# A change to a kernel

A Trainium2 kernel in raw Bass for eight cores. Each change is traced through the code before it is run; then its result is given, and at the end why.

## The inputs

From the reference program:

~~~python
kernel_name = 'mk_perceiver_d1_seqx_r2_5f099f'
~~~

The reference program's inputs, by name, type and shape, before any split over the cores:

~~~text
x: float32 [32, 64, 512]
ctx_512: float32 [32, 512, 256]
L0_xattn_Wq: float32 [512, 512]
L0_xattn_bq: float32 [512]
L0_xattn_Wk: float32 [256, 512]
L0_xattn_bk: float32 [512]
L0_xattn_Wv: float32 [256, 512]
L0_xattn_bv: float32 [512]
L0_attn_Wq: float32 [512, 512]
L0_attn_bq: float32 [512]
L0_attn_gq: float32 [512]
L0_attn_betaq: float32 [512]
L0_attn_Wk: float32 [512, 512]
L0_attn_bk: float32 [512]
L0_attn_gk: float32 [512]
L0_attn_betak: float32 [512]
L0_attn_Wv: float32 [512, 512]
L0_attn_bv: float32 [512]
L0_attn_gv: float32 [512]
L0_attn_betav: float32 [512]
L0_attn_Wfq: float32 [512, 512]
L0_attn_bfq: float32 [512]
L0_attn_Wfk: float32 [512, 512]
L0_attn_bfk: float32 [512]
L0_attn_ga: float32 [512]
L0_attn_ba: float32 [512]
L0_attn_W1: float32 [512, 2048]
L0_attn_b1: float32 [2048]
L0_attn_W2: float32 [2048, 512]
L0_attn_b2: float32 [512]
L0_ffn_gate_w: float32 [512, 8]
L0_ffn_experts: float32 [8, 512, 512]
~~~

## The kernel

This version passes the check below. Parts that the changes do not touch are left out, as marked.

~~~python
import concourse.bass as bass
from concourse import mybir
from contextlib import ExitStack
CORES = 8
B, NQ, D = 32, 64, 512
BC = B // CORES
NK, KD = 512, 256
H, DH = 16, 32
MLP = 2048
E, SLOTS = 8, 8
P = 128
TOK = BC * NQ
T = TOK // P
BPT = P // NQ
DC, CC, KC = D // P, KD // P, NK // P
# ... lines 16 to 22 left out
UNIT = 1024
STAGES, RING = 8, 8
LAG = 3
U_XQ, U_XK, U_XV, U_Q, U_K, U_V, U_FQ, U_FK, U_MLP = 0, 2, 3, 4, 6, 8, 10, 12, 14
# ... lines 27 to 35 left out
U_EXP = U_MLP + 2 * MLP_UNITS
GATHERED = 5
DENSE = E - GATHERED
U_GATHERED = U_EXP + 2 * DENSE
# ... lines 40 to 49 left out
for _name, _width in [("ident", P), ("block_mask", KVW), ("off_batch", TOK), ("head_of_row", H), ("row_to_feature", P),
# ... lines 51 to 57 left out
COLS = ["x_bq", "x_bk", "bfq", "bfk"]
# ... lines 59 to 63 left out
LOADED = list(range(U_FQ)) + [U_FK, U_FK + 1, U_FQ, U_FQ + 1] + list(range(U_MLP, U_GATHERED))
SPLIT = [u for u in LOADED if u not in NATIVE]
RINGED = [u for u in SPLIT if u not in BORROWED]
FINISHED = list(range(U_FQ)) + [U_FQ, U_FQ + 1, U_FK, U_FK + 1] + list(range(U_MLP, U_GATHERED))
# ... lines 68 to 76 left out
def splittable(done):
    if done < U_W1[EARLY]:
        return max(STAGES + done, STAGES + U_FK + 1)
    return max(u for u in range(U_GATHERED) if all(freed_by(v) <= done for v in SPLIT if v <= u))
def split_upto(u):
    return SPLIT[:SPLIT.index(u) + 1]
def stage_slot(n):
    return n % STAGES
def in_stage(u):
    return stage_slot(SPLIT.index(u))
def second_half(j):
    return stage_slot(len(SPLIT) + j)
def build(nc, d, out):
# ... lines 90 to 95 left out
    AX = mybir.AxisListType.X
    PARTS = ((0, 0), (0, 1), (1, 0))
    ctx = ExitStack()
    with ctx:
        def sb(name, shape, dt=fp32):
            return ctx.enter_context(nc.sbuf_tensor(name, shape, dt))
        def sem(name):
            return ctx.enter_context(nc.semaphore(name))
# ... lines 104 to 108 left out
        col = {n: cols[:, i * DC:(i + 1) * DC] for i, n in enumerate(COLS)}
# ... lines 110 to 119 left out
        stage = sb("stage", [P, STAGES, UNIT])
        ring = sb("ring", [P, RING, 2, UNIT], f32r)
        xT = sb("xT", [P, 2, DC, TOK], f32r)
        G_SLOTS = 4
        gT = sb("gT", [P, G_SLOTS, 2, 2, TOK], f32r)
        oT = sb("oT", [P, 2, CC, TOK], f32r)
        qT = sb("qT", [P, 2, DC, TOK], f32r)
        kT = sb("kT", [P, 2, DC, TOK], f32r)
        bk_pair = sb("bk_pair", [P, DC, 2], f32r)
# ... lines 129 to 136 left out
        def place(width):
            at[0] += width
            return area[:, at[0] - width:at[0]]
        qn = place(W).rearrange("p (t f) -> p t f", t=T)
        pqT = qn.rearrange("p t f -> p (t f)").rearrange("p (c q) -> p c q", c=DC)
        kv = place(BC * DC * KVW)
        kn = kv[:, 0:W].rearrange("p (t f) -> p t f", t=T)
        kv = kv.rearrange("p (b c w) -> p b c w", b=BC, c=DC)
        sv = place(T * DC * KVW).rearrange("p (t c w) -> p t c w", t=T, c=DC)
        g32 = place(W).rearrange("p (s f q) -> p s f q", s=2, f=2)
        DENSE_PRODUCTS = DENSE * T
        KEPT = DENSE_PRODUCTS - 4
        kept = area[:, 0:KEPT * D].rearrange("p (n f) -> p n f", n=KEPT)
        held = area[:, KEPT * D:KEPT * D + PARTED * UNIT].rearrange("p (j k f) -> p j k f", j=PARTED, k=2)
        tail_at = KEPT * D + PARTED * UNIT
        wonT = area[:, tail_at:tail_at + 2 * T * P].rearrange("p (g t r) -> p g t r", g=2, t=T)
        routedT = area[:, tail_at + 2 * T * P:tail_at + 2 * T * P + DC * T * ROUTED].rearrange("p (k r) -> p k r", k=DC)
        assert tail_at + 2 * T * P + DC * T * ROUTED <= at[0]
        pk = place(W).rearrange("p (t f) -> p t f", t=T)
        y = pk
        on = place(W).rearrange("p (t f) -> p t f", t=T)
        wcode = on[:, 0, 0:T * P].rearrange("p (t s) -> p t s", t=T)
        wgate = on[:, 1, 0:T * P].rearrange("p (t s) -> p t s", t=T)
        lm = place(TOK)
        picks = lm[:, 0:T * P]
        s0kv = place(BC * DC * HC).rearrange("p (b c h) -> p b c h", b=BC, c=DC)
        gates_t = place(P)
        aT = sb("aT", [P, CC * TOK])
        o32 = aT[:, :].rearrange("p (t c) -> p t c", t=T)
# ... lines 166 to 172 stand in the diff
        probe = sb("probe", [P, DC, BC])
        pm = sb("pm", [P, T, DC, DH])
        phi0 = sb("phi0", [P, DC])
        zero_key = sb("zero_key", [P, DC, HC])
        lneg = sb("lneg", [P, T, 2])
        lsm = sb("lsm", [P, T, 4])
        s0in = sb("s0in", [P, T, BPT * DC])
        den = sb("den", [P, T, DC, HC])
        gates = sb("gates", [P, R])
        top_v = sb("top_v", [P, BPT, SLOTS])
        top_i = sb("top_i", [P, BPT, SLOTS], u32)
        top_f = sb("top_f", [P, BS])
        best = sb("best", [P, 2, T])
        spare = probs[:, :, :].rearrange("p t k -> p (t k)")
        chosen = spare[:, 0:T * ROUTED].rearrange("p (t r) -> p t r", t=T)
        won = spare[:, T * ROUTED:T * ROUTED + 2 * T * P].rearrange("p (g t r) -> p g t r", g=2, t=T)
        raw_T = xn.rearrange("p t (c q) -> p t c q", c=DC)
        spare_T = pT[:, :, :, :].rearrange("p t k q -> p (t k q)")
        routed = (spare_T[:, 0:D], spare_T[:, D:D + WIDTH])
        def native(u):
            return (g32.rearrange("p s f q -> p (s f q)"), spare, spare_T)[U_W1.index(u)]
        def half(u, w):
            if u in BORROWED:
                return (qT, kT)[u - U_EXP][:, w].rearrange("p c q -> p (c q)")
            return ring[:, slot_of(u), w, :]
        gate_of = sb("gate_of", [P, R])
        NORMS = ["x", "x1", "q", "k", "v", "o", "y"]
        bn = {n: sb("bn_" + n, [P, T, 6]) for n in NORMS}
        mv = {n: sb("mv_" + n, [P, T, 2]) for n in NORMS}
        var_eps = {n: sb("var_eps_" + n, [P, T]) for n in NORMS}
        rstd = {n: sb("rstd_" + n, [P, T]) for n in NORMS}
        banks = ctx.enter_context(nc.psum_tensor("banks", [P, 8, 512], fp32))
        col_inv = banks[:, 1, 2 * R:3 * R]
        row_sum = banks[:, 1, 3 * R:3 * R + T]
        XT_BANKS = {"x": (2, 3), "x1": (2, 3), "o": (6, 4), "y": (6, 7)}
        XT_NTH = {"x": 0, "x1": 1, "o": 2, "y": 3}
        GATE_BANK = 0
        RAW_BANK = 1
        S0_BANKS = (3, 5)
        XQ_BANKS, XK_BANKS = (0, 1, 6, 7), slice(0, 2)
        Q_BANKS, K_BANKS, V_BANKS = (0, 4), (1, 5), (6, 2)
        QT_BANKS, KT_BANKS = (7, 3), (0, 4)
        LOGIT_BANKS, FK_BANKS = QT_BANKS, K_BANKS
        FQ_BANKS = (5, 4)
        KV_PAIRS = ((0, 6), (2, 4))
        ND_PAIRS = (0, 2)
        ON_BANKS = (7, 5)
        H1_BANKS = (0, 1, 7, 5)
        EXPERT_BANKS = (4, 5, 6, 7)
        GATHER_BANKS, ROUTED_BANKS, WON_BANK = (0, 2), (3, 0), 1
        SCATTERS = [(0, 0, PIECES), (1, 0, PIECES // 2), (1, PIECES // 2, PIECES)]
        def piece(n):
            return slice(n * WIDTH, (n + 1) * WIDTH)
        def scattered(t, a, b):
            return banks[:, t * PIECES + a:t * PIECES + b, 0:WIDTH]
        def bank(k):
            return banks[:, k, :]
        def two_banks(k):
            return banks[:, k:k + 2, 0:2 * KVW].rearrange("p a (k w) -> p a k w", k=2)
        def split(ap, n):
            return ap.rearrange("p (a b) -> p a b", a=n)
        def bc(ap, n, shape):
            return ap.unsqueeze(n).broadcast_to(shape)
        def chunks(ap):
            return split(ap, 2)
        def logits_of(t):
            b = bank(LOGIT_BANKS[t])
            return b[:, 0:P], b[:, P:P + 1]
        def scores_of(t):
            b = bank(LOGIT_BANKS[t])
            return b[:, 2 * P:2 * P + H], b[:, 3 * P:3 * P + BPT * DC]
        def q_bank(f):
            return bank(XQ_BANKS[f])[:, 0:TOK]
        def tile_cols(t):
            return slice(t * P, (t + 1) * P)
        in_x = [sem(f"in_x{t}") for t in range(T)]
        in_ident, in_const, in_cols, in_rows, in_bias = (
            sem(n) for n in ("in_ident", "in_const", "in_cols", "in_rows", "in_bias"))
# ... lines 251 to 257 stand in the diff
        mv_ready = {n: sem("mv_ready_" + n) for n in NORMS}
        rstd_ready = {n: sem("rstd_ready_" + n) for n in NORMS}
        norm_ready = {n: sem("norm_ready_" + n) for n in NORMS}
        dve_chain, pool_chain = sem("dve_chain"), sem("pool_chain")
        zeroed, idle_ready = sem("zeroed"), sem("idle_ready")
        bias_high, bias_ready, vec_high, vec_pairs = (sem(n) for n in ("bias_high", "bias_ready", "vec_high", "vec_pairs"))
        gs_mm, raw_mm, raw_ready, mean_ready = (sem(n) for n in ("gs_mm", "raw_mm", "raw_ready", "mean_ready"))
        xn_added, res_ready = [sem(f"xn_added{t}") for t in range(T)], sem("res_ready")
        xT_mm, xT_hi, xT_lo = sem("xT_mm"), sem("xT_hi"), sem("xT_lo")
        qT_hi, qT_lo = sem("qT_hi"), sem("qT_lo")
        aT_ready, s0_mm, s0_ready = sem("aT_ready"), sem("s0_mm"), sem("s0_ready")
        sc_mm, abias_ready, probs_ready, rl_ready = (sem(n) for n in ("sc_mm", "abias_ready", "probs_ready", "rl_ready"))
        pT_mm, pT_ready, pv_mm, o_ready = (sem(n) for n in ("pT_mm", "pT_ready", "pv_mm", "o_ready"))
        oT_mm, oT_hi, oT_lo = sem("oT_mm"), sem("oT_hi"), sem("oT_lo")
        x1_ready, x2_ready = sem("x1_ready"), sem("x2_ready")
        QT_mm, QT_hi, QT_lo = sem("QT_mm"), sem("QT_hi"), sem("QT_lo")
        KT_mm, KT_hi, KT_lo = sem("KT_mm"), sem("KT_hi"), sem("KT_lo")
        ones_set, zero_done = sem("ones_set"), sem("zero_done")
        tanh_0, tanh_q, pq_ready = sem("tanh_0"), sem("tanh_q"), sem("pq_ready")
        tanh_k, pk_ready = sem("tanh_k"), sem("pk_ready")
        pm_ready, lg_mm, lm_ready, exp_ready = sem("pm_ready"), sem("lg_mm"), sem("lm_ready"), sem("exp_ready")
        score_ready, ex_mm, a32_ready = sem("score_ready"), sem("ex_mm"), sem("a32_ready")
        kv_mm, kv_block, kv_ready, nd_mm = sem("kv_mm"), sem("kv_block"), sem("kv_ready"), sem("nd_mm")
        g_raw, g_ready = sem("g_raw"), sem("g_ready")
        gl_mm, gates_ready = sem("gl_mm"), sem("gates_ready")
        cs_mm, sink_done, gates_mm, picks_ready, picks_mm = (
            sem(n) for n in ("cs_mm", "sink_done", "gates_mm", "picks_ready", "picks_mm"))
        kept_ready, added, x3_ready, out_done = (sem(n) for n in ("kept_ready", "added", "x3_ready", "out_done"))
        in_gathered = [sem(f"in_gathered{i}") for i in range(2)]
        won_zeroed, chosen_ready, won_ready, won_mm, wonT_ready = (
            sem(n) for n in ("won_zeroed", "chosen_ready", "won_ready", "won_mm", "wonT_ready"))
        gather_mm, routedT_ready, routed_mm, routed_ready, scatter_mm = (
            sem(n) for n in ("gather_mm", "routedT_ready", "routed_mm", "routed_ready", "scatter_mm"))
        def wait_low(eng, u):
# ... lines 292 to 298 stand in the diff
            else:
                eng.wait_ge(in_unit[in_stage(u)], 16 * (SPLIT.index(u) // STAGES + 1))
        NTH = {"x_v": 1, "q": 2, "k": 3, "v": 4, "fk": 5, "w2": 6, "experts": 7}
        LAST_UNIT = {"x_v": U_XV, "q": U_Q + 1, "k": U_K + 1, "v": U_V + 1, "fk": U_FK + 1, "w2": U_EXP - 1}
        def wait_tile(eng, n, t):
            if t == 0:
                eng.wait_ge(tile0_mm, NTH[n])
            else:
                eng.wait_ge(unit_mm, finished(LAST_UNIT[n]))
        def whole(i, j):
            if i == 0:
                return rows[:, 2 * j:2 * j + 2, :] if j < WHOLE else held[:, j - WHOLE]
            return split(stage[:, second_half(j), :], 2)
        def wait_expert(eng, e, t):
            if t == 0:
                eng.wait_ge(tile0_mm, NTH["experts"] + e)
            else:
                eng.wait_ge(unit_mm, U_EXP + 2 * (e + 1))
        def low(eng, u):
            wait_high(eng, u)
            return eng.tensor_tensor(half(u, 1), stage[:, in_stage(u), :], half(u, 0).bitcast(fp32), ALU.subtract)
        block = ctx.enter_context(nc.Block())
        @block.sync
        def _(sp):
            def unit(u):
                if u in NATIVE:
                    if u == U_W1[0]:
                        sp.wait_ge(pT_mm, T)
                        sp.wait_ge(pv_mm, T)
                    sp.dma_start(native(u), d["weights"][u]).then_inc(in_native, 16)
                else:
# ... lines 330 to 332 left out
                    sp.dma_start(stage[:, in_stage(u), :], d["weights"][u]).then_inc(in_unit[in_stage(u)], 16)
# ... lines 334 to 342 left out
            for t in range(T):
                part = slice(t * HALF // T, (t + 1) * HALF // T)
# ... lines 345 to 357 left out
            for j in range(GATHERED):
                sp.dma_start(whole(0, j), d["weights"][U_GATHERED + j].rearrange("p (k f) -> p k f", k=2))\
                    .then_inc(in_gathered[0], 16)
            for j in range(GATHERED):
                wait_low(sp, SPLIT[len(SPLIT) + j - STAGES])
                sp.dma_start(whole(1, j), d["weights"][U_GATHERED + GATHERED + j].rearrange("p (k f) -> p k f", k=2))\
                    .then_inc(in_gathered[1], 16)
            for n, (t, a, b) in enumerate(SCATTERS):
                part = slice(a * WIDTH, b * WIDTH)
                sp.wait_ge(x3_ready, n + 1)
                sp.dma_start(out[t][:, part], res[:, t, part]).then_inc(out_done, 16)
            sp.wait_ge(out_done, 16 * len(SCATTERS))
        @block.gpsimd
        def _(pool):
            count = [0]
            def edge(ins):
                ins.then_inc(pool_chain, 1)
                count[0] += 1
                return count[0]
            def rsqrt(n, t):
                pool.wait_ge(mv_ready[n], t + 1)
                v = edge(pool.tensor_scalar(var_eps[n][:, t:t + 1], mv[n][:, t, 1:2], LN_EPS, None, ALU.add))
                pool.wait_ge(pool_chain, v)
                pool.tensor_tensor(rstd[n][:, t:t + 1], var_eps[n][:, t:t + 1], minus_half[:, :], ALU.pow)\
                    .then_inc(rstd_ready[n], 1)
            done = [0]
            def lows(upto):
                for u in split_upto(upto)[done[0]:]:
                    if u in POOL_UNITS:
                        low(pool, u).then_inc(lo_pool, 1)
                done[0] = len(split_upto(upto))
            def add_norm(t):
                pool.wait_ge(norm_ready["x1"], t + 1)
                pool.tensor_tensor(res[:, t, :], res[:, t, :], xn[:, t, :], ALU.add).then_inc(xn_added[t], 1)
            v = edge(pool.memset(minus_half[:, :], -0.5))
            pool.memset(pm[:, :, :, :], 0.0).then_inc(zeroed, 1)
# ... lines 394 to 399 stand in the diff
            rsqrt("x1", 1)
            pool.wait_ge(pv_mm, T)
            pool.memset(sv[:, :, :, P:KVW], 1.0).then_inc(ones_set, 1)
            def residual(t):
                pool.wait_ge(norm_ready["o"], t + 1)
                pool.wait_ge(xn_added[t], 1)
                pool.tensor_tensor(res[:, t, :], res[:, t, :], on[:, t, :], ALU.add).then_inc(res_ready, 1)
            rsqrt("q", 0)
            lows(8)
            rsqrt("k", 0)
            lows(9)
            rsqrt("q", 1)
            lows(12)
            rsqrt("k", 1)
            lows(10)
            rsqrt("v", 0)
            lows(11)
            rsqrt("v", 1)
            add_norm(1)
            lows(U_W1[3])
            lows(U_W1[3] + 1)
            rsqrt("o", 0)
            lows(U_W1[3] + 3)
            rsqrt("o", 1)
            residual(0)
            residual(1)
            pool.wait_ge(unit_mm, finished(U_W1[EARLY - 1]))
            pool.memset(won, 0.0).then_inc(won_zeroed, 1)
            lows(U_EXP - 1)
            for t in range(T):
                rsqrt("y", t)
        @block.scalar
# ... lines 432 to 438 stand in the diff
                        act.wait_ge(unit_mm, finished(freed_by(u)))
                    act.copy(half(u, 0), stage[:, in_stage(u), :]).then_inc(hi_split, 1)
                done[0] = max(done[0], len(upto))
            def high_halves(dst, t, bk, mm, nth, ready):
                act.wait_ge(mm, nth)
                for i in range(2):
                    act.copy(dst[:, 0, 2 * i:2 * i + 2, tile_cols(t)], split(bank(bk), DC)[:, 2 * i:2 * i + 2, :])\
# ... lines 446 to 457 stand in the diff
                    f = 2 * u + o
                    act.activation(qT[:, 0, f, :], q_bank(f), ACT.Identity,
                                   bias=col["x_bq"][:, f:f + 1]).then_inc(qT_hi, 1)
            act.activation(phi0[:, :], col["bfk"], ACT.Tanh).then_inc(tanh_0, 1)
            act.wait_ge(unit_mm, U_XK + 1)
            act.copy(aT, banks[:, XK_BANKS, 0:TOK]).then_inc(aT_ready, 1)
            def cross_probs(t):
                act.wait_ge(abias_ready, t + 1)
                act.activation(probs[:, t, :], bank(6 + t), ACT.Exp, bias=abias[:, t:t + 1],
                               accum_out=lsum[:, t:t + 1]).then_inc(probs_ready, 1)
            def probs_copy(t):
                act.wait_ge(pT_mm, t + 1)
                act.copy(pT[:, t], split(bank(2 + t), KC)).then_inc(pT_ready, 1)
            def attended_copy(t):
                act.wait_ge(pv_mm, t + 1)
                act.wait_ge(rl_ready, t + 1)
                act.activation(o32[:, t, :], bank(t)[:, 0:KD], ACT.Copy, scale=rl[:, t:t + 1]).then_inc(o_ready, 1)
            def attended_high(t):
                act.wait_ge(oT_mm, t + 1)
                act.copy(oT[:, 0, :, tile_cols(t)], split(bank(2 + t)[:, 0:CC * P], CC)).then_inc(oT_hi, 1)
            highs(3)
            cross_probs(0)
            act.wait_ge(in_const, 16)
            act.copy(ones_r[:, :], c["ones"])
            probs_copy(0)
            cross_probs(1)
            act.wait_ge(in_bias, 16 * QUADS)
            for i in range(2):
                act.activation(bias[:, i * D:(i + 1) * D], bias_raw[:, i * D:(i + 1) * D], ACT.Copy, scale=c["bias_sign"])\
# ... lines 487 to 490 left out
            highs(6)
# ... lines 492 to 494 left out
            highs(8)
            norm_high("x1", 1)
            highs(9)
            def queries_high(t):
                high_halves(qT, t, QT_BANKS[t], QT_mm, t + 1, QT_hi)
# ... lines 500 to 509 left out
            def query_features(u):
                act.wait_ge(unit_mm, finished(U_FQ + u))
                halves = chunks(bank(FQ_BANKS[u]))
                for o in range(2):
                    f = 2 * u + o
                    ins = act.activation(halves[:, o, :], halves[:, o, :], ACT.Tanh, bias=col["bfq"][:, f:f + 1])
# ... lines 516 to 529 left out
            highs(12)
            keys_high(0)
            highs(13)
            queries_high(1)
            highs(11)
# ... lines 535 to 537 left out
            highs(U_W1[3])
# ... lines 539 to 541 left out
            highs(U_W1[3] + 1)
            query_features(1)
            highs(U_W1[3] + 2)
# ... lines 545 to 548 left out
            highs(U_W1[3] + 4)
            attended_T(1)
            norm_high("o", 1)
            highs(STAGES + U_FK + 1)
            for u in range(MLP_UNITS):
# ... lines 554 to 556 left out
                for o in range(2):
                    f = 2 * u + o
                    ins = act.activation(g32[:, u % 2, o, :], bank(H1_BANKS[u % 4])[:, o * TOK:(o + 1) * TOK], ACT.Gelu,
                                         bias=b1c[:, f:f + 1])
                ins.then_inc(g_raw, 1)
                highs(splittable(U_W1[u] - (u < EARLY)))
# ... lines 563 to 566 left out
            highs(U_GATHERED - 1)
# ... lines 568 to 585 left out
        def _(dve):
            count = [0]
            def edge(ins):
                ins.then_inc(dve_chain, 1)
                count[0] += 1
                return count[0]
            def after(v):
                dve.wait_ge(dve_chain, v)
            done = [0]
            def lows(upto):
                upto = split_upto(min(upto, U_GATHERED - 1))
                for u in upto[done[0]:]:
                    if u not in POOL_UNITS:
                        low(dve, u).then_inc(lo_dve, 1)
                done[0] = max(done[0], len(upto))
            def stats(n, t, ap):
                after(edge(dve.bn_stats(bn[n][:, t, :], ap)))
                dve.bn_aggr(mv[n][:, t, :], bn[n][:, t, :]).then_inc(mv_ready[n], 1)
            def norm(n, t, out_, in_):
                dve.wait_ge(rstd_ready[n], t + 1)
                dve.tensor_scalar(out_, in_, mv[n][:, t, 0:1], rstd[n][:, t:t + 1], ALU.subtract, ALU.mult)\
                    .then_inc(norm_ready[n], 1)
            def like(vector, ap):
                return split(vector, DC) if len(ap.shape) == 3 else vector
            def centre(n, t, out_, in_, gain):
                dve.wait_ge(mv_ready[n], t + 1)
                return edge(dve.scalar_tensor_tensor(out_, in_, mv[n][:, t, 0:1], like(row[gain], in_), ALU.subtract, ALU.mult))
            def scale(n, t, out_, in_, shift, centred):
                after(centred)
                dve.wait_ge(rstd_ready[n], t + 1)
                dve.scalar_tensor_tensor(out_, in_, rstd[n][:, t:t + 1], like(row[shift], in_), ALU.mult, ALU.add)\
                    .then_inc(norm_ready[n], 1)
            def low_halves(dst, t, bk, hi, nth, ready):
                dve.wait_ge(hi, 2 * nth + 2)
                for i in range(2):
                    dve.tensor_tensor(dst[:, 1, 2 * i:2 * i + 2, tile_cols(t)], split(bank(bk), DC)[:, 2 * i:2 * i + 2, :],
                                      dst[:, 0, 2 * i:2 * i + 2, tile_cols(t)].bitcast(fp32), ALU.subtract)\
                        .then_inc(ready, 1)
            def norm_low(n, t):
                low_halves(xT, t, XT_BANKS[n][t], xT_hi, XT_NTH[n] * T + t, xT_lo)
            dve.memset(idle[:, :], 0.0).then_inc(idle_ready, 1)
            for t in range(T):
                dve.wait_ge(in_x[t], 16)
# ... lines 629 to 654 stand in the diff
            dve.wait_ge(in_const, 16)
            dve.wait_ge(tanh_0, 1)
            after(edge(dve.tensor_scalar(phi0[:, :], phi0[:, :], 1.0, None, ALU.add)))
            zk_done = edge(dve.tensor_tensor(zero_key[:, :, :], bc(phi0[:, :], 2, [P, DC, HC]),
                                             bc(c["block_mask"][:, P:KVW], 1, [P, DC, HC]), ALU.mult))
            def attended_low(t):
                dve.wait_ge(oT_hi, t + 1)
                dve.tensor_tensor(oT[:, 1, :, tile_cols(t)], split(bank(2 + t)[:, 0:CC * P], CC),
                                  oT[:, 0, :, tile_cols(t)].bitcast(fp32), ALU.subtract).then_inc(oT_lo, 1)
            for i in range(2):
                dve.wait_ge(bias_high, i + 1)
                part = slice(i * D, (i + 1) * D)
                dve.scalar_tensor_tensor(bias[:, part], bias_raw[:, part], c["bias_low"], bias[:, part].bitcast(fp32),
                                         ALU.mult, ALU.add).then_inc(bias_ready, 1)
                if i == 0:
                    attended_low(0)
            wait_tile(dve, "x_v", 0)
            stats("x1", 0, bank(4))
            norm("x1", 0, xn[:, 0, :], bank(4))
            attended_low(1)
            dve.wait_ge(norm_ready["x1"], 1)
            dve.tensor_tensor(res[:, 0, :], bank(4), xn[:, 0, :], ALU.add).then_inc(xn_added[0], 1)
            norm_low("x1", 0)
            wait_tile(dve, "x_v", 1)
            dve.tensor_tensor(res[:, 1, :], bank(5), res[:, 1, :], ALU.add).then_inc(x1_ready, 1)
            dve.wait_ge(x1_ready, 1)
            stats("x1", 1, res[:, 1, :])
            norm("x1", 1, xn[:, 1, :], res[:, 1, :])
            lows(7)
# ... lines 684 to 696 left out
            def queries_low(t):
                low_halves(qT, t, QT_BANKS[t], QT_hi, t, QT_lo)
            def keys_low(t):
                low_halves(kT, t, KT_BANKS[t], KT_hi, t, KT_lo)
            def probes(t):
                pairs = slice(t * BPT, (t + 1) * BPT)
                dve.wait_ge(QT_mm, t + 1)
                v = edge(dve.tensor_reduce(probe[:, :, pairs], bank(QT_BANKS[t]).rearrange("p (c b q) -> p c b q", c=DC, b=BPT),
                                           AX, ALU.add))
                dve.wait_ge(zeroed, 1)
                after(v)
# ... lines 708 to 711 left out
            def probe_max(t):
                lw, _ = logits_of(t)
                dve.wait_ge(lg_mm, t + 1)
                after(edge(dve.tensor_tensor(lw, lw, c["off_batch"][:, tile_cols(t)], ALU.add)))
                after(edge(dve.tensor_reduce(lneg[:, t, 0:1], lw, AX, ALU.max)))
                dve.tensor_scalar(lneg[:, t, 1:2], lneg[:, t, 0:1], 0.0, -1.0, ALU.max, ALU.mult).then_inc(lm_ready, 1)
            def probe_scores(t):
                lw, s0_exp = logits_of(t)
                dve.wait_ge(exp_ready, t + 1)
                after(edge(dve.tensor_tensor(lsm[:, t, 2:3], lsm[:, t, 0:1], s0_exp, ALU.add)))
                after(edge(dve.reciprocal(lsm[:, t, 3:4], lsm[:, t, 2:3])))
                dve.tensor_scalar(lm[:, tile_cols(t)], lw, lsm[:, t, 3:4], None, ALU.mult)
                mine = slice(t * BPT * DC, (t + 1) * BPT * DC)
                dve.scalar_tensor_tensor(s0in[:, t, :], s0_exp.broadcast_to([P, BPT * DC]), lsm[:, t, 3:4],
                                         c["row_is_bc"][:, mine], ALU.mult, ALU.mult).then_inc(score_ready, 1)
            def weighted_keys(t):
                score, by_batch = scores_of(t)
                dve.wait_ge(ex_mm, t + 1)
                after(zk_done)
                s0_done = edge(dve.tensor_tensor(
# ... lines 732 to 735 left out
                dve.scalar_tensor_tensor(by_head, by_head, 1.0, bc(score, 2, [P, H, DH]), ALU.add, ALU.mult).then_inc(pk_ready, 1)
                return s0_done
            def blocks(t, s0_done):
                dve.wait_ge(kv_mm, t + 1)
                after(s0_done)
                for bt in range(BPT):
# ... lines 742 to 746 left out
                    after(edge(dve.tensor_tensor(sums, sums, s0kv[:, t * BPT + bt].rearrange("p (a k) h -> p a k h", a=2), ALU.add)))
# ... lines 748 to 753 left out
            def inverses(t):
                dve.wait_ge(nd_mm, t + 1)
                after(edge(dve.tensor_scalar(den[:, t, :, :].rearrange("p (a k) h -> p a k h", a=2),
                                             products(t)[:, :, :, P:KVW], DEN_EPS, None, ALU.add)))
                return edge(dve.reciprocal(den[:, t, :, :], den[:, t, :, :]))
            def attended(t):
                after(inverses(t))
                for a in range(2):
                    v = edge(dve.tensor_tensor(
# ... lines 763 to 765 left out
                after(v)
# ... lines 767 to 782 left out
            lows(13)
# ... lines 784 to 805 left out
            lows(STAGES + U_FK + 1)
            for u in range(MLP_UNITS):
# ... lines 808 to 810 left out
                after(edge(dve.tensor_copy(gT[:, u % G_SLOTS, 0], g32[:, u % 2])))
                dve.tensor_tensor(gT[:, u % G_SLOTS, 1], g32[:, u % 2], gT[:, u % G_SLOTS, 0].bitcast(fp32), ALU.subtract)\
                    .then_inc(g_ready, 1)
                lows(splittable(U_W1[u] - (u < EARLY)))
            def x2(t):
                wait_tile(dve, "w2", t)
                dve.wait_ge(res_ready, t + 1)
                dve.tensor_tensor(res[:, t, :], bank(2 + t), res[:, t, :], ALU.add).then_inc(x2_ready, 1)
# ... lines 819 to 826 left out
            def gate_values(t):
                dve.wait_ge(mean_ready, t + 1)
                dve.wait_ge(gl_mm, t + 1)
                return edge(dve.scalar_tensor_tensor(gates[:, t * E:(t + 1) * E], bank(GATE_BANK)[:, t * E:(t + 1) * E],
                                                     rstd["y"][:, t:t + 1], mean_part[:, t, :], ALU.mult, ALU.subtract))
            dve.wait_ge(gs_mm, 1)
            after(edge(dve.tensor_copy(gate_sum[:, :], bank(GATE_BANK)[:, T * E:(T + 1) * E])))
# ... lines 834 to 836 left out
            lows(U_GATHERED - 2)
            gate_values(0)
            lows(U_GATHERED - 1)
# ... lines 840 to 842 left out
            after(gate_values(1))
            dve.tensor_scalar(gates[:, :], gates[:, :], GATE_MIN, None, ALU.max).then_inc(gates_ready, 1)
            y_norm(1)
            for r in range(SINKHORN_ROUNDS):
                dve.wait_ge(cs_mm, r + 1)
                after(edge(dve.reciprocal(col_inv, bank(1)[:, 0:R])))
                after(edge(dve.tensor_tensor(gates[:, :], gates[:, :], col_inv, ALU.mult)))
                after(edge(dve.tensor_reduce(row_sum, split(gates[:, :], T), AX, ALU.add)))
                after(edge(dve.reciprocal(row_sum, row_sum)))
# ... lines 852 to 856 left out
            after(edge(dve.tensor_copy(gates_t[0:R], bank(0)[0:R, 0:P])))
            for b in range(BPT):
                v = edge(dve.max(top_v[0:R, b, :], gates_t[0:R, b * NQ:(b + 1) * NQ]))
            after(v)
            for b in range(BPT):
                v = edge(dve.max_index(top_i[0:R, b, :], top_v[0:R, b, :], gates_t[0:R, b * NQ:(b + 1) * NQ]))
            after(v)
            for b in range(BPT):
                v = edge(dve.tensor_scalar(top_f[0:R, b * SLOTS:(b + 1) * SLOTS], top_i[0:R, b, :], float(b * NQ), None, ALU.add))
            after(v)
# ... lines 867 to 871 left out
            after(edge(dve.scalar_tensor_tensor(wcode, slots, c["token_id"], bc(c["slot_code"], 1, [P, T, P]),
                                                ALU.is_equal, ALU.mult)))
            after(edge(dve.tensor_reduce(best[:, 0, :], wcode, AX, ALU.max)))
            after(edge(dve.tensor_scalar(best[:, 1, :], best[:, 0, :], 0.5, None, ALU.max)))
            after(edge(dve.tensor_tensor(wcode, wcode, bc(best[:, 1, :], 2, [P, T, P]), ALU.is_equal)))
# ... lines 877 to 887 left out
            after(edge(dve.tensor_tensor(by_expert[0], by_expert[1], bc(gates[:, :], 2, [P, R, BS]), ALU.mult)))
            after(edge(dve.tensor_reduce(gate_of[:, :], by_expert[0], AX, ALU.add)))
            last = {}
            for i, n in enumerate(ADD_ORDER):
# ... lines 892 to 900 left out
                dve.scalar_tensor_tensor(res[:, t, :], product, gate_of[:, t * E + e:t * E + e + 1], res[:, t, :],
                                         ALU.mult, ALU.add).then_inc(added, 1)
                last[t] = i + 1
            for n, (t, a, b) in enumerate(SCATTERS):
# ... lines 905 to 907 left out
                dve.tensor_tensor(part, part, scattered(t, a, b), ALU.add).then_inc(x3_ready, 1)
        @block.tensor
        def _(pe):
# ... lines 911 to 918 left out
            BY_OUTPUT = [(o, part, k) for o in range(2) for part in PARTS for k in range(DC)]
            BY_PART = [(o, part, k) for part in PARTS for o in range(2) for k in range(DC)]
            BY_INPUT = [(o, part, 2 * i + k) for i in range(2) for o in range(2) for part in PARTS for k in range(2)]
            def chunks_of(bk):
                return [bank(bk)[:, o * TOK:(o + 1) * TOK] for o in range(2)]
            def stationary(u, outs, x, ready=lambda l, k: None, order=BY_OUTPUT):
                wait_high(pe, u)
                met, done = set(), [0, 0]
                for o, (w, l), k in order:
                    if w == 1 and "low" not in met:
                        wait_low(pe, u)
                        met.add("low")
                    if (l, k) not in met:
                        ready(l, k)
                        met.add((l, k))
                    at = k * 256 + o * P
                    ins = pe.matmul(outs[o], half(u, w)[:, at:at + P], x[:, l, k, :],
                                    start=(done[o] == 0), stop=(done[o] == len(PARTS) * DC - 1))
                    done[o] += 1
                ins.then_inc(unit_mm, 1)
# ... lines 939 to 943 left out
            def moving(u, out_, x, first=False, last=True, between=lambda k: None, ready=lambda l: None):
                wait_high(pe, u)
                for n, (w, l) in enumerate(PARTS):
# ... lines 947 to 950 left out
                    for k in range(2):
                        ins = pe.matmul(out_, x(l, k), half(u, w)[:, k * D:(k + 1) * D],
# ... lines 953 to 955 left out
            def projection(u, t, bks, xT_, bias_=None, ready=lambda l, i: None, between=lambda: None, within=lambda k: None):
                if bias_ is not None:
                    add_bias(bank(bks[t]), bias_)
                for i in range(2):
                    ins = moving(u + i, bank(bks[t]), lambda l, k: xT_[:, l, 2 * i + k, tile_cols(t)], last=(i == 1),
                                 ready=lambda l: ready(l, i), between=lambda k: within(6 * i + k))
                    if t == T - 1:
                        ins.then_inc(unit_mm, 1)
                    if i == 0:
                        between()
                if t == 0:
                    ins.then_inc(tile0_mm, 1)
            def norm_transposes(n, t, bk, src, mm):
                pe.wait_ge(norm_ready[n], t + 1)
                transposes(bk, lambda k: src[:, t, k * P:(k + 1) * P], DC).then_inc(mm, 1)
            def x_transposes(n, t, src):
                norm_transposes(n, t, XT_BANKS[n][t], src, xT_mm)
            def half_ready(n, t, i, l=1):
                pe.wait_ge(xT_lo if l == 1 else xT_hi, 2 * (XT_NTH[n] * T + t) + i + 1)
            def both_ready(n):
                def ready(l, k):
                    if k % 2 == 0:
                        half_ready(n, T - 1, k // 2, l)
                return ready
            pe.wait_ge(idle_ready, 1)
            def load_up(n, bk=7):
                for _ in range(n):
                    pe.matmul(bank(bk), res[:, 0, 0:P], res[:, 0, :], start=True, stop=True)
            keep_clock(8)
            pe.wait_ge(in_x[0], 16)
            load_up(2)
            pe.wait_ge(in_ident, 16)
            for t in range(T):
                x_transposes("x", t, xn)
            load_up(1)
# ... lines 991 to 1008 stand in the diff
                for k in range(CC):
                    for bt in range(BPT):
                        b = t * BPT + bt
# ... lines 1012 to 1017 stand in the diff
            def probs_context(t, chunks=range(KC)):
                pe.wait_ge(in_ctx[t], 16)
                pe.wait_ge(pT_ready, t + 1)
                for k in chunks:
                    for bt in range(BPT):
                        ins = pe.matmul(bank(t)[bt * NQ:(bt + 1) * NQ, 0:KD], pT[:, t, k, bt * NQ:(bt + 1) * NQ],
                                        ctxs[:, t * BPT + bt, k, :], start=(k == 0), stop=(k == KC - 1))
                if k == KC - 1:
                    ins.then_inc(pv_mm, 1)
            def attended_transposes(t):
                pe.wait_ge(o_ready, t + 1)
                transposes(2 + t, lambda k: o32[:, t, k * P:(k + 1) * P], CC).then_inc(oT_mm, 1)
            def attended_values(t):
                moving(U_XV, bank(4 + t), lambda l, k: oT[:, l, k, tile_cols(t)],
                       ready=lambda l: pe.wait_ge((oT_hi, oT_lo)[l], t + 1))\
                    .then_inc(unit_mm if t == T - 1 else tile0_mm, 1)
            probs_transposes(0)
            pe.matmul(bank(4), ident, res[:, 0, :], start=True, stop=False)
            probs_context(0)
            probs_transposes(1)
            add_bias(bank(4), "x_bv", first=False)
            attended_transposes(0)
            add_bias(bank(5), "x_bv")
            probs_context(1, range(KC // 2))
            attended_values(0)
            probs_context(1, range(KC // 2, KC))
            add_bias(bank(Q_BANKS[0]), "bq")
            attended_transposes(1)
# ... lines 1046 to 1055 left out
            def probe_logits(t):
# ... lines 1057 to 1059 left out
                for l in range(2):
                    for k in range(DC):
                        ins = pe.matmul(lw[k * DH:(k + 1) * DH, :], pm[:, t, k, :], kT[:, l, k, tile_cols(t)].bitcast(fp32),
                                        start=(l == 0), stop=(l == 1))
                ins.then_inc(lg_mm, 1)
            def token_scores(t):
                pe.wait_ge(score_ready, t + 1)
                score, by_batch = scores_of(t)
                pe.matmul(score, lm[:, tile_cols(t)], c["head_of_row"], start=True, stop=True)
# ... lines 1069 to 1074 left out
            def query_features(u):
                if u == 1:
                    pe.wait_ge(KT_lo, 2 * T)
                stationary(U_FQ + u, chunks_of(FQ_BANKS[u]), qT, lambda l, k: pe.wait_ge((QT_hi, QT_lo)[l], 2 + k // 2 + 1))
# ... lines 1079 to 1100 left out
            def early_up(u, t):
                wait_unit(pe, U_W1[u])
                pe.wait_ge(a32_ready, t + 1)
                for o in range(2):
                    for k in range(DC):
                        at = k * 256 + o * P
                        ins = pe.matmul(bank(H1_BANKS[u])[:, o * TOK + t * P:o * TOK + (t + 1) * P],
# ... lines 1108 to 1144 left out
            def down(u, t, between=lambda k: None):
                last = u == MLP_UNITS - 1
                ins = moving(U_W2[u], bank(2 + t), lambda l, k: gT[:, u % G_SLOTS, l, k, tile_cols(t)], last=last, between=between)
# ... lines 1148 to 1151 left out
            for what, u in MLP_ORDER[EARLY:-SKEW]:
                if what == "w1":
                    if u >= 4:
                        pe.wait_ge(g_raw, u - 3)
                    stationary(U_W1[u], chunks_of(H1_BANKS[u % 4]), xT,
# ... lines 1157 to 1205 left out
            def dense(n, i):
# ... lines 1207 to 1209 left out
                ins = moving(U_EXP + 2 * e + i, bank(EXPERT_BANKS[n % len(EXPERT_BANKS)]),
                             lambda l, k: xT[:, l, 2 * i + k, tile_cols(t)],
# ... lines 1212 to 1256 left out
            def from_parted(t):
                for n in range(PIECES):
                    mine = slice(n * P // PIECES, (n + 1) * P // PIECES)
# ... lines 1260 to 1268 left out
def constants():
# ... lines 1270 to 1280 left out
    put("off_batch", np.where(b[:, None] == np.arange(TOK)[None, :] // NQ, 0.0, -1e30))
# ... lines 1282 to 1292 left out
def kernel(**inputs):
# ... lines 1294 to 1298 left out
    def stationary(w):
        return [w[:, j:j + 256].reshape(4, P, 256).transpose(1, 0, 2).reshape(P, UNIT) for j in range(0, w.shape[1], 256)]
# ... lines 1301 to 1303 left out
    w1, w2 = stationary(at["W1"]), moving(at["W2"])
    units = stationary(a["L0_xattn_Wq"]) + stationary(a["L0_xattn_Wk"].T) + moving(a["L0_xattn_Wv"])
    units += moving(at["Wq"]) + moving(at["Wk"]) + moving(at["Wv"]) + stationary(at["Wfq"]) + moving(at["Wfk"])
    units += [(w1 if what == "w1" else w2)[u] for what, u in MLP_ORDER]
    experts = [moving(a["L0_ffn_experts"][e]) for e in range(E)]
    units += [half for e in range(DENSE) for half in experts[e]]
# ... lines 1310 to 1324 left out
    for core in range(CORES):
# ... lines 1326 to 1338 left out
~~~

## The check

Each version is built for the chip and then run in the instruction-level simulator with its race detector on. The run must end, and the outputs must be finite and agree with the reference within bounds. A version can fail by a data race, a semaphore race, a deadlock, NaN or inf, wrong values, a read of memory that it has not written, or a refusal by the build. The simulator fills memory that was never written with NaN and refuses most reads of bytes that still belong to an earlier tile. The race detector takes semaphore waits and drains, with what follows from them, as order. Queue order serves between TensorE's matmuls and transposes, except in the row-tile case below; on another engine it does not order a compute instruction's write after an earlier compute instruction's read, whatever the distance. It also counts as data races, when nothing orders them, two engines on one PSUM bank and 32-partition quadrant, reads included; two matmuls from different row tiles of one tiling mode into one bank and quadrant; and two Pool instructions in which different Q7 cores both read or both write the same 16 partitions, the cores being counted from each operand's start partition. A wait on an engine's compute instruction covers its earlier compute instructions. Most reads of SBUF or PSUM bytes last written under another tensor's name are refused, padding included.

## Change 1, to the kernel above

~~~diff
--- before.py
+++ after.py
@@ -166,7 +166,7 @@
         aT = aT[:, :].rearrange("p (c q) -> p c q", c=CC)
         minus_half = sb("minus_half", [P, 1])
         s0 = sb("s0", [P, T])
-        amax = sb("amax", [P, T, 2])
+        amax = sb("amax", [P, T, 1])
         abias = sb("abias", [P, T])
         lsum = sb("lsum", [P, T])
         rl = sb("rl", [P, T])
@@ -251,7 +251,7 @@
         in_ctx, in_ctxT = [sem(f"in_ctx{t}") for t in range(T)], sem("in_ctxT")
         in_unit = [sem(f"in_unit{s}") for s in range(STAGES)]
         in_native = sem("in_native")
-        hi_split = sem("hi_split")
+        first_high, hi_split = sem("first_high"), sem("hi_split")
         lo_dve, lo_pool = sem("lo_dve"), sem("lo_pool")
         unit_mm = sem("unit_mm")
         tile0_mm = sem("tile0_mm")
@@ -292,7 +292,10 @@
             on_pool = u in POOL_UNITS
             eng.wait_ge(lo_pool if on_pool else lo_dve, len([v for v in split_upto(u) if (v in POOL_UNITS) == on_pool]))
         def wait_high(eng, u):
-            eng.wait_ge(hi_split, len(split_upto(u)))
+            if u == U_XQ:
+                eng.wait_ge(first_high, 1)
+            else:
+                eng.wait_ge(hi_split, len(split_upto(u)) - 1)
         def wait_unit(eng, u):
             if u in NATIVE:
                 eng.wait_ge(in_native, 16 * (U_W1.index(u) + 1))
@@ -394,6 +397,9 @@
             pool.wait_ge(pool_chain, v)
             for t in range(T):
                 rsqrt("x", t)
+            lows(0)
+            pool.wait_ge(vec_high, 1)
+            pool.tensor_tensor(bk_pair[:, :, 1], col["x_bk"], bk_pair[:, :, 0].bitcast(fp32), ALU.subtract).then_inc(vec_pairs, 1)
             lows(4)
             rsqrt("x1", 0)
             lows(6)
@@ -432,7 +438,7 @@
         def _(act):
             done = [0]
             def highs(upto):
-                upto = split_upto(min(upto, U_GATHERED - 1))
+                upto = split_upto(min(upto, U_GATHERED - 1))[1:]
                 for u in upto[done[0]:]:
                     wait_unit(act, u)
                     if freed_by(u) >= 0:
@@ -446,12 +452,12 @@
                         .then_inc(ready, 1)
             def norm_high(n, t):
                 high_halves(xT, t, XT_BANKS[n][t], xT_mm, XT_NTH[n] * T + t + 1, xT_hi)
-            highs(0)
             norm_high("x", 0)
             norm_high("x", 1)
-            highs(2)
+            highs(1)
             act.wait_ge(in_cols, 16)
             act.copy(bk_pair[:, :, 0], col["x_bk"]).then_inc(vec_high, 1)
+            highs(2)
             for u in range(2):
                 act.wait_ge(unit_mm, U_XQ + u + 1)
                 for o in range(2):
@@ -629,26 +635,29 @@
                 stats("x", t, res[:, t, :])
             for t in range(T):
                 norm("x", t, xn[:, t, :], res[:, t, :])
+            wait_unit(dve, U_XQ)
+            dve.tensor_copy(half(U_XQ, 0), stage[:, in_stage(U_XQ), :]).then_inc(first_high, 1)
             norm_low("x", 0)
             norm_low("x", 1)
             lows(2)
-            dve.wait_ge(vec_high, 1)
-            dve.tensor_tensor(bk_pair[:, :, 1], col["x_bk"], bk_pair[:, :, 0].bitcast(fp32), ALU.subtract).then_inc(vec_pairs, 1)
             for f in range(DC):
                 dve.wait_ge(qT_hi, f + 1)
                 dve.scalar_tensor_tensor(qT[:, 1, f, :], q_bank(f),
                                          col["x_bq"][:, f:f + 1], qT[:, 0, f, :].bitcast(fp32),
                                          ALU.add, ALU.subtract).then_inc(qT_lo, 1)
-            dve.wait_ge(s0_mm, 1)
             for t in range(T):
-                dve.tensor_reduce(s0[:, t:t + 1], bank(S0_BANKS[t])[:, 0:2], AX, ALU.add).then_inc(s0_ready, 1)
-            dve.wait_ge(s0_ready, T)
-            for t in range(T):
+                if t == 0:
+                    dve.wait_ge(s0_mm, 1)
+                    dve.tensor_reduce(s0[:, 0:1], bank(S0_BANKS[0])[:, 0:2], AX, ALU.add).then_inc(s0_ready, 1)
                 dve.wait_ge(sc_mm, t + 1)
-                after(edge(dve.tensor_reduce(amax[:, t, 0:1], bank(6 + t), AX, ALU.max)))
-                after(edge(dve.tensor_tensor(amax[:, t, 1:2], amax[:, t, 0:1], s0[:, t:t + 1], ALU.add)))
-                dve.tensor_tensor(abias[:, t:t + 1], s0[:, t:t + 1], amax[:, t, 1:2], ALU.subtract)\
-                    .then_inc(abias_ready, 1)
+                max_done = edge(dve.tensor_reduce(amax[:, t, 0:1], bank(6 + t), AX, ALU.max))
+                if t == 1:
+                    dve.wait_ge(s0_mm, 2)
+                    dve.tensor_reduce(s0[:, 1:2], bank(S0_BANKS[1])[:, 0:2], AX, ALU.add).then_inc(s0_ready, 1)
+                after(max_done)
+                dve.wait_ge(s0_ready, t + 1)
+                dve.scalar_tensor_tensor(abias[:, t:t + 1], amax[:, t, 0:1], s0[:, t:t + 1], s0[:, t:t + 1],
+                                         ALU.add, ALU.subtract, reverse1=True).then_inc(abias_ready, 1)
             for t in range(T):
                 dve.wait_ge(probs_ready, t + 1)
                 dve.reciprocal(rl[:, t:t + 1], lsum[:, t:t + 1]).then_inc(rl_ready, 1)
@@ -991,18 +1000,15 @@
             for u in range(2):
                 stationary(U_XQ + u, [q_bank(2 * u + o) for o in range(2)], xT, both_ready("x") if u == 0 else lambda l, k: None,
                            BY_PART if u == 0 else BY_OUTPUT)
-            def by_key_bias(chunks):
-                for t in range(T):
-                    for k in chunks:
-                        for l in range(2):
-                            ins = pe.matmul(bank(S0_BANKS[t])[:, 0:2], qT[:, l, k, tile_cols(t)], bk_pair[:, k, :],
-                                            start=(k == 0 and l == 0), stop=(k == DC - 1 and l == 1))
-                return ins
+            def by_key_bias(t):
+                for k in range(DC):
+                    for l in range(2):
+                        ins = pe.matmul(bank(S0_BANKS[t])[:, 0:2], qT[:, l, k, tile_cols(t)], bk_pair[:, k, :],
+                                        start=(k == 0 and l == 0), stop=(k == DC - 1 and l == 1))
+                ins.then_inc(s0_mm, 1)
+            stationary(U_XK, [banks[:, XK_BANKS][:, o, 0:TOK] for o in range(2)], qT, lambda l, k: pe.wait_ge((qT_hi, qT_lo)[l], k + 1), BY_INPUT)
             pe.wait_ge(vec_pairs, 1)
-            pe.wait_ge(qT_lo, 2)
-            by_key_bias(range(2))
-            stationary(U_XK, [banks[:, XK_BANKS][:, o, 0:TOK] for o in range(2)], qT, lambda l, k: pe.wait_ge((qT_hi, qT_lo)[l], k + 1), BY_INPUT)
-            by_key_bias(range(2, DC)).then_inc(s0_mm, 1)
+            by_key_bias(0)
             pe.wait_ge(in_ctxT, 16)
             pe.wait_ge(aT_ready, 1)
             for t in range(T):
@@ -1012,6 +1018,7 @@
                         ins = pe.matmul(bank(6 + t)[bt * NQ:(bt + 1) * NQ, :], aT[:, k, b * NQ:(b + 1) * NQ], ctxT[:, k, b, :],
                                         start=(k == 0), stop=(k == CC - 1))
                 ins.then_inc(sc_mm, 1)
+            by_key_bias(1)
             def probs_transposes(t):
                 pe.wait_ge(probs_ready, t + 1)
                 transposes(2 + t, lambda k: probs[:, t, k * P:(k + 1) * P], KC).then_inc(pT_mm, 1)
~~~

### Trace

1. The hunks, in order.
- `amax` shrinks from [P, T, 2] to [P, T, 1].
- A new semaphore `first_high` stands beside `hi_split`.
- `wait_high` uses `first_high >= 1` for `U_XQ`, and `hi_split >= len(split_upto(u)) - 1` otherwise.
- Pool gains `lows(0)`, a wait on `vec_high`, and the low half of `bk_pair`, incrementing `vec_pairs`.
- ACT's `highs` drops the first unit by `[1:]`.
- ACT loses `highs(0)`, calls `highs(1)` before the bias copy, and `highs(2)` after it.
- DVE gains the high copy of unit 0 and loses the `bk_pair` work. Its `s0`/`amax`/`abias` block is reordered and fused.
- PE: `by_key_bias` now runs per tile, on banks 3 and 5. The waits on `vec_pairs` and `qT_lo >= 2` no longer stand before the XK product, and only the one on `vec_pairs` returns, after it.
- PE: `by_key_bias(1)` moves behind the score matmuls.

2. `amax`: the new code touches only `amax[:, t, 0:1]`, for t = 0 and 1. Both indices are in bounds.

3. Do the counts of `hi_split` agree with the waits? `SPLIT` starts 0, 1, 2, since those units belong to `range(U_FQ)`. `highs(1)` takes `[0, 1][1:] = [1]` and increments once; `wait_high(1)` asks 2 - 1 = 1. `highs(2)` gives `[1, 2]`, `done[0] = 1`, so unit 2 is the second increment, and `wait_high(2)` asks 3 - 1 = 2. For a middle unit, 7, the list has 8 entries, 7 are incremented, and 7 is asked. The last split unit follows the same difference of one. The counts agree.

4. Who writes the high half of unit 0? DVE does `wait_unit(dve, U_XQ)`, which is `in_unit[0] >= 16`, then `dve.tensor_copy(half(U_XQ, 0), stage[:, in_stage(U_XQ), :]).then_inc(first_high, 1)`. Source and destination are SBUF, [P, 1024] each, with an f32r output as in the `gT` copy. PE and whichever engine makes the low half go through `wait_high`, hence `first_high >= 1`. The membership of `POOL_UNITS` is left out. In either case the low follows `first_high`: on Pool through `lows(0)`, on DVE through `lows(2)`, which comes after the copy. The read is covered.

5. Can Pool and ACT block each other? Pool waits for `vec_high`. ACT reaches that increment after `norm_high("x", 0)`, `norm_high("x", 1)`, `highs(1)` and `in_cols`. The norm highs need PE transposes, which need DVE's norms, which need Pool's `rsqrt("x", t)`, and those stand before `lows(0)`. `lows(0)` needs at most DVE's copy, directly after the norms. No cycle arises.

6. The new Pool instruction reads `col["x_bk"]` and `bk_pair[:, :, 0]`, both SBUF, and writes `bk_pair[:, :, 1]` on all 128 partitions. ACT waited `in_cols >= 16` before the copy that raises `vec_high`, so both sources are ordered. All operands start at partition 0, so each core stays on its own 16 partitions. No PSUM operand is involved, which the Trainium skill's PSUM page would forbid to GpSimd. DVE lost its own `vec_high` wait, yet its `x_bq` read follows `qT_hi`, incremented by ACT after `in_cols`. That closes too.

7. What did the removed PE wait protect? Before, `pe.wait_ge(qT_lo, 2)` stood in front of the XK product. After the change PE goes from the two XQ products directly to:
`stationary(U_XK, [banks[:, XK_BANKS][:, o, 0:TOK] for o in range(2)], qT, lambda l, k: pe.wait_ge((qT_hi, qT_lo)[l], k + 1), BY_INPUT)`.
`XK_BANKS = slice(0, 2)`, so output o = 0 is bank 0, columns 0 to 255. `XQ_BANKS = (0, 1, 6, 7)`, so `q_bank(0)` is also bank 0, columns 0 to 255 (TOK = 4 * 64 = 256). The bytes are identical.

8. Who reads bank 0 at that time? ACT reads `q_bank(0)` and increments `qT_hi` to 1. DVE then does `dve.wait_ge(qT_hi, f + 1)` with f = 0 and reads `q_bank(0)` in the `scalar_tensor_tensor` that writes `qT[:, 1, 0, :]`, incrementing `qT_lo` to 1. DVE's read starts only after `qT_hi >= 1`.

9. Does PE wait for that DVE read before writing bank 0? `BY_INPUT` begins i = 0, o = 0, part (0, 0), k = 0, then k = 1.
- Before the first matmul: `wait_high(pe, 2)` asks `hi_split >= 2`, an ACT event that comes before ACT's `qT` activations.
- w = 0, so there is no `wait_low`.
- `ready(0, 0)` asks `qT_hi >= 1`, again from ACT.
- The matmul writes `outs[0]`, bank 0, with start set.
- Second matmul: `ready(0, 1)` asks `qT_hi >= 2`, also ACT; it writes bank 0 again.
- Third matmul: part (0, 1), k = 0: `ready(1, 0)` asks `qT_lo >= 1`. This is the first wait on DVE's read, two matmuls too late.

10. Could an earlier PE wait imply it? The XQ products wait on xT halves and on unit highs and lows. `qT_hi = 1` needs `unit_mm >= 1`, that is the completion of unit 0. DVE's read of bank 0 therefore comes after unit 0, while PE runs unit 1. Unit 1's waits concern its weights, whose DVE lows (`lows(2)`) precede the `qT` loop in DVE's queue. A wait on those does not cover a later DVE instruction. In most timings the read may finish during unit 1's 24 matmuls, but no semaphore says so. The pair PE write and DVE read of bank 0, all quadrants, is unordered; it is also the two-engine bank conflict of the Trainium skill's PSUM page.

11. Is bank 1 affected? o = 1 first comes after part (0, 1) of o = 0, which asked `qT_lo >= 1` and then `>= 2`. DVE's reads of banks 0 and 1 are complete by then. Only bank 0 is exposed.

12. The `s0` path. XK's later `ready` calls reach `qT_hi >= 4` and `qT_lo >= 4`, and `vec_pairs` is waited before `by_key_bias(0)`. DVE reads bank 3 after `s0_mm >= 1` and bank 5 after `s0_mm >= 2`. PE next writes bank 3 in `probs_transposes(1)` after `probs_ready >= 2`, which follows `abias_ready >= 2` and both reads; bank 5 is written later still. `max_done` and `s0_ready >= t + 1` order the fused op. With `reverse1=True` it gives s0 - (amax + s0), the former value. This part holds.

13. Weighing: counts, new operands and the `s0` reordering hold. The fault found is the first XK matmul on bank 0, ordered against ACT's read but not DVE's. The missing edge exists on every schedule, and it lies early in the kernel. The forecast is a data race on PSUM bank 0.

Verdict before the run: it fails with a data race (chance of passing: 4 in 100).

### Result

The version failed with a data race.

~~~text
PsumBankConflict: PSUM bank conflict (core 0): PE WRITE(banks) and the earlier DVE READ(banks) both use PSUM bank 0, partitions 0-31, and nothing orders them: the earlier instruction is DVE instruction #14 and engine PE is only synchronized with DVE instructions through #13.
Prior Instruction I-535 : DVE TensorScalarPtr wait:S[qT_hi]>=1 out=[dt.float32r@qT_set+1024:[[2048, 128], [1, 256]]] in=[dt.float32@banks_set:[[4096, 128], [1, 256]], dt.float32@cols_set:[[64, 128], [1, 1]], dt.float32@qT_set:[[2048, 128], [1, 256]]] op0=AluOpType.add reverse0=False op1=AluOpType.subtract reverse1=False apply_transpose=False is_tensor_scalar_addr=False is_scalar_tensor_tensor=True is_tensor_tensor_scan=False negate_second_output=False  update:S[qT_lo]++1
Current Instruction I-1088 :  PE Matmult wait:S[qT_hi]>=1 out=[dt.float32@banks_set:[[4096, 128], [1, 256]]] in=[dt.float32r@qT_set:[[2048, 128], [1, 256]], dt.float32r@ring_set+4096:[[16384, 128], [1, 128]]] start_tensor_calc=True stop_tensor_calc=False tile_size=(128, 128) tile_position=(0, 0) 
~~~

## Trying a fix

Step 9 found it: I-535 is the DVE read of `q_bank(0)`, and I-1088, the first XK matmul, waits only for `qT_hi` >= 1. The removed `qT_lo` wait supplied the edge. PE needs `qT_lo` >= 1 before that matmul; bank 1 stays covered, as step 11 says.

~~~diff
--- before.py
+++ after.py
@@ -1007,4 +1007,5 @@
                                         start=(k == 0 and l == 0), stop=(k == DC - 1 and l == 1))
                 ins.then_inc(s0_mm, 1)
+            pe.wait_ge(qT_lo, 1)
             stationary(U_XK, [banks[:, XK_BANKS][:, o, 0:TOK] for o in range(2)], qT, lambda l, k: pe.wait_ge((qT_hi, qT_lo)[l], k + 1), BY_INPUT)
             pe.wait_ge(vec_pairs, 1)
~~~

The first `qT_lo` increment sits on the DVE read of bank 0, so the wait puts that read before every XK write. It brings no cycle: that DVE instruction needs `qT_hi` >= 1 and unit highs, none of which needs XK. Banks 3, 5, 6 and 7 look ordered by the later waits. The remaining risk is a left-out line that uses `hi_split` or the moved unit 0 copy, which the first fault could have hidden. Chance of passing: 88 in 100.

The patched version passed the check.

The run confirms that the wait closes the reported pair and that no other fault shows in the simulator; the patched version was not run on a chip. It cures the fault without more order than bank 0 needs. What it gives up is the start of XK's first two matmuls ahead of DVE's read, which was the fault itself. The rest of the change stays, though no run tested its hunks one by one. The same wait could also stand in XK's `ready` callback for l = 0, k = 0.

## Why change 1 failed

The deciding rule is the checker's, and the Trainium skill's PSUM page gives the chip's side of it: two engines on one bank and quadrant need an order between them. Before the change `pe.wait_ge(qT_lo, 2)`, in front of `by_key_bias(range(2))` and XK, covered DVE's reads of `q_bank(0)` and `q_bank(1)`.

A chip could be harmed too. XK's first matmul has its start flag set and can replace the value before DVE subtracts. An actual overlap raises the collision error, and the colliding reader mostly gets wrong data, by the same page.

The trace in hindsight. The forecast before the first run was right, and by the real cause. Steps 7 to 9 decided it: same bank and columns, then a first XK matmul that waits only on `qT_hi`.

Step 10 has one false clause: DVE's read comes "while PE runs unit 1". The code gives only a lower bound, after unit 0 by way of `unit_mm` and `qT_hi`; nothing ends it before unit 1 does. The step's conclusion, that no semaphore says so, is correct. Its 24 matmuls recount as 2 * 3 * 4.

Step 4 left the membership of `POOL_UNITS` open because those lines are left out, and covered both cases. The patched version keeps the reordered `s0` path, the split of `hi_split` and the Pool `bk_pair` work, so the closings in steps 3 to 6 and 12 held in the simulator. Step 11 held too: with only `qT_lo` >= 1 asked before XK, bank 1 raised no report.

To carry over. When a wait is removed or moved behind a matmul group, list, for each bank and quadrant that the group writes, every other engine that may still be using it. Check that what PE has waited for before the group's first matmul there, directly or through a chain of waits, covers each of those uses. A wait that comes after that matmul is too late.
